# A change to a kernel

A Trainium2 kernel in raw Bass. Each change is traced through the code before it is run; then its result is given, and at the end why.

## The kernel

This version passes the check below.

~~~python
import concourse.bass as bass
from concourse import mybir
from contextlib import ExitStack
TABLES = 39
def build_tower(nc, dense_t, ids, tables, w1_fwd, w1_rev, b1, w2_t, b2, w_top1, b_top1, w_top2,
                b_top2, w_top3, y_out):
    F32, F32R, I32 = mybir.dt.float32, mybir.dt.float32r, mybir.dt.int32
    ALU = mybir.AluOpType
    ACT = mybir.ActivationFunctionType
    AX = mybir.AxisListType.X
    P = 128
    BATCH, FIELDS = ids.shape
    D = tables[0].shape[1]
    S = b1.shape[0]
    BLOCKS = BATCH // P
    TILES = 4
    STEPS_PER_BLOCK = D // TILES
    STEPS = BLOCKS * STEPS_PER_BLOCK
    LEAD = 2
    SHIFTS = (FIELDS + 1) // 2
    PAIRS = FIELDS * SHIFTS
    KS = P // FIELDS
    KR = KS * FIELDS
    KT = -(-SHIFTS // KS)
    k_rows = [min(KR, PAIRS - KR * t) for t in range(KT)]
    WIDE = FIELDS + SHIFTS - 1
    STEP_X0 = FIELDS * TILES
    NS = TILES * P
    PAIR = 2
    GM = 4
    KINDS = "AVAVAAVAAV"
    NG = len(KINDS)
    groups = [(g, min(GM, FIELDS - GM * g)) for g in range(NG)]
    V_GROUPS = [x for x in groups if KINDS[x[0]] == "V"]
    A_GROUPS = [x for x in groups if KINDS[x[0]] == "A"]
    NV, NA = len(V_GROUPS), len(A_GROUPS)
    V_OPS = sum(n for _, n in V_GROUPS)
    ADDS = NA - 2
    V_RING, A_RING = 2, 4
    assert (TILES * NV) % V_RING == 0 and (TILES * NA) % A_RING == 0
    assert KINDS[-1] == "V" and GM * NG >= FIELDS and all(n == GM for _, n in A_GROUPS)
    T_AT = 20
    STAGE_AT = T_AT - 3
    X0T_AT = T_AT + 2
    L1_AT = [11, 14, 18, 21, 25, 28, 32]
    PAIRS_AT = [at - 3 for at in L1_AT]
    RELU_AT = L1_AT[-1] + 1
    LO_AT = RELU_AT + 2
    P1_AT = 3
    FINISH_AT = [(2, 1), (2, 2), (2, 3), (3, 0), (3, 1)]
    HID1, HID2 = w_top1.shape[1], w_top2.shape[1]
    C1, C2 = HID1 // P, HID2 // P
    DENSE = dense_t.shape[0]
    ctx = ExitStack()
    with ctx:
        def sb(name, shape, dt=F32):
            return ctx.enter_context(nc.sbuf_tensor(name, shape, dt))
        def pb(name, shape):
            return ctx.enter_context(nc.psum_tensor(name, shape, F32))
        def sem(name):
            return ctx.enter_context(nc.semaphore(name))
        ids_sb = sb("ids_sb", [P, BLOCKS * FIELDS], I32)
        ids_blk = sb("ids_blk", [P, FIELDS], I32)
        rows = sb("rows", [P, FIELDS * D])
        x0 = sb("x0", [P, STEPS * STEP_X0])
        x0_step = sb("x0_step", [P, STEP_X0])
        x0_t = sb("x0_t", [PAIR * FIELDS, TILES // PAIR, P])
        scratch = nc.dram_tensor("x0_scratch", (WIDE, NS), F32, kind="Internal").ap()
        near = sb("near", [KR, NS])
        far = sb("far", [KR, KT, NS])
        pairs = sb("pairs", [KR, KT, NS])
        ident = sb("ident", [P, P])
        ones = sb("ones", [P, P])
        w1f = sb("w1f", [KR, KT, S])
        w1r = sb("w1r", [KR, KT, S])
        w1s = sb("w1s", [KR, KT, S])
        w2 = sb("w2", [S, FIELDS * S])
        w2_hi = sb("w2_hi", [S, FIELDS * S], F32R)
        w2_lo = sb("w2_lo", [S, FIELDS * S], F32R)
        b1c = sb("b1c", [S, 1])
        b2r = sb("b2r", [P, S])
        x1 = sb("x1", [S, NS])
        x1_hi = sb("x1_hi", [S, NS], F32R)
        x1_lo = sb("x1_lo", [S, NS], F32R)
        prod = sb("prod", [P, NA, GM * S])
        psum_g = sb("psum_g", [P, 2, GM * S])
        acc = sb("acc", [P, 2, 2 * S])
        fold = sb("fold", [P, GM * S])
        total = sb("total", [P, S])
        p1 = sb("p1", [S, STEPS * P])
        p2 = sb("p2", [P, STEPS * S])
        p1_t = sb("p1_t", [S, BATCH])
        p2_n = sb("p2_n", [P, BLOCKS, S])
        p2_t = sb("p2_t", [S, BATCH])
        dense = sb("dense", [DENSE, BATCH])
        wt1 = sb("wt1", [P, 2, HID1])
        wt1_dense = sb("wt1_dense", [DENSE, HID1])
        wt2 = sb("wt2", [P, C1, HID2])
        wt3 = sb("wt3", [P, C2])
        bt1 = sb("bt1", [P, C1])
        bt2 = sb("bt2", [P, C2])
        hid1 = sb("hid1", [P, C1, BATCH])
        hid2 = sb("hid2", [P, C2, BATCH])
        y_sb = sb("y_sb", [1, BATCH])
        yv = [pb(f"yv{i}", [P, GM * S]) for i in range(V_RING)]
        ya = [pb(f"ya{i}", [P, GM * S]) for i in range(A_RING)]
        x0_ps = pb("x0_ps", [PAIR * FIELDS, TILES // PAIR * P])
        x1_ps = pb("x1_ps", [P, NS])
        ids_in = sem("ids_in")
        w1_in = sem("w1_in")
        w2_in = sem("w2_in")
        bias_in = sem("bias_in")
        mlp_in = sem("mlp_in")
        ones_set = sem("ones_set")
        ident_set = sem("ident_set")
        ids_staged = sem("ids_staged")
        rows_in = sem("rows_in")
        x0_ready = sem("x0_ready")
        w1_fold = sem("w1_fold")
        w2_hi_set = sem("w2_hi_set")
        w2_lo_set = sem("w2_lo_set")
        x0_staged = sem("x0_staged")
        x0t_full = sem("x0t_full")
        x0t_set = sem("x0t_set")
        scratch_in = sem("scratch_in")
        factors_in = sem("factors_in")
        pairs_done = sem("pairs_done")
        l1_done = sem("l1_done")
        x1_done = sem("x1_done")
        hi_done = sem("hi_done")
        lo_done = sem("lo_done")
        p1_done = sem("p1_done")
        ya_full = sem("ya_full")
        yv_full = sem("yv_full")
        prod_done = sem("prod_done")
        added = sem("added")
        macs = sem("macs")
        fold_a = sem("fold_a")
        fold_b = sem("fold_b")
        fold_c = sem("fold_c")
        fold_d = sem("fold_d")
        p2_done = sem("p2_done")
        p_sums = sem("p_sums")
        p2t_full = sem("p2t_full")
        p2t_set = sem("p2t_set")
        h1_full = sem("h1_full")
        h1_set = sem("h1_set")
        h2_full = sem("h2_full")
        h2_set = sem("h2_set")
        y_full = sem("y_full")
        y_set = sem("y_set")
        y_stored = sem("y_stored")
        def x0_scalar(i, q, m):
            return x0[:, bass.ds(i * STEP_X0 + (m * TILES + q), 1)]
        def w2_cols(w, g, n):
            return w[:, GM * g * S:(GM * g + n) * S]
        block = ctx.enter_context(nc.Block())
        @block.sync
        def _(sp):
            sp.dma_start(ids_sb[:].rearrange("p (k f) -> p k f", f=FIELDS),
                         ids.rearrange("(k p) f -> p k f", p=P)).then_inc(ids_in, 16)
            full = KR * (KT - 1)
            for dst, src in ((w1f, w1_fwd), (w1r, w1_rev)):
                sp.dma_start(dst[:, 0:KT - 1, :],
                             src[0:full, :].rearrange("(t p) s -> p t s", p=KR)).then_inc(w1_in, 16)
                sp.dma_start(dst[0:k_rows[-1], KT - 1, :], src[full:PAIRS, :]).then_inc(w1_in, 16)
            sp.dma_start(b1c[:], b1.rearrange("(s a) -> s a", a=1)).then_inc(bias_in, 16)
            sp.dma_start(b2r[:], b2.partition_broadcast(P)).then_inc(bias_in, 16)
            sp.dma_start(w2[:], w2_t).then_inc(w2_in, 16)
            sp.dma_start(dense[:], dense_t).then_inc(mlp_in, 16)
            sp.dma_start(wt1[:], w_top1[0:2 * P, :].rearrange("(k p) n -> p k n", p=P)).then_inc(mlp_in, 16)
            sp.dma_start(wt1_dense[:], w_top1[2 * P:2 * P + DENSE, :]).then_inc(mlp_in, 16)
            sp.dma_start(wt2[:], w_top2.rearrange("(k p) n -> p k n", p=P)).then_inc(mlp_in, 16)
            sp.dma_start(wt3[:], w_top3).then_inc(mlp_in, 16)
            sp.dma_start(bt1[:], b_top1).then_inc(mlp_in, 16)
            sp.dma_start(bt2[:], b_top2).then_inc(mlp_in, 16)
            def spread_factors(i):
                sp.wait_ge(x0t_set, i + 1)
                for r in range(PAIR):
                    to = scratch.rearrange("f (j r b) -> f j r b", r=PAIR, b=P)[:, :, r, :]
                    of = x0_t[r * FIELDS:(r + 1) * FIELDS]
                    sp.dma_start(to[0:FIELDS], of).then_inc(scratch_in, 16)
                    sp.dma_start(to[FIELDS:WIDE], of[0:WIDE - FIELDS]).then_inc(scratch_in, 16)
                sp.wait_ge(scratch_in, (i + 1) * (32 * PAIR))
                if not (isinstance(i, int) and i == 0):
                    sp.wait_ge(l1_done, i)
                for j in range(KS):
                    part = slice(j * FIELDS, (j + 1) * FIELDS)
                    n = len(range(j, SHIFTS, KS))
                    src = bass.AP(scratch.tensor, j * NS, [[NS, FIELDS], [KS * NS, n], [1, NS]])
                    sp.dma_start(near[part, :], scratch[0:FIELDS, :]).then_inc(factors_in, 16)
                    sp.dma_start(far[part, 0:n, :], src).then_inc(factors_in, 16)
            spread_factors(0)
            with nc.sync.Fori(1, STEPS) as i:
                spread_factors(i)
            sp.wait_ge(y_set, 1)
            sp.dma_start(y_out.rearrange("b a -> a b"), y_sb[:]).then_inc(y_stored, 16)
            sp.wait_ge(y_stored, 16)
        @block.gpsimd
        def _(pool):
            def stage_ids(blk):
                nc.gpsimd.tensor_copy(ids_blk[:], ids_sb[:, bass.ds(blk * FIELDS, FIELDS)]).then_inc(ids_staged, 1)
                pool.wait_ge(ids_staged, blk + 1)
            def gather(fields):
                for f in fields:
                    nc.gpsimd.indirect_dma_start(
                        out=rows[:, f * D:(f + 1) * D], out_offset=None, in_=tables[f],
                        in_offset=bass.IndirectOffsetOnAxis(ap=ids_blk[:, f:f + 1], axis=0)).then_inc(rows_in, 16)
            def spread_x0(blk):
                pool.wait_ge(rows_in, (blk + 1) * (16 * FIELDS))
                n = STEPS_PER_BLOCK * STEP_X0
                nc.gpsimd.tensor_copy(
                    x0[:, bass.ds(blk * n, n)].rearrange("p (k f t) -> p k f t", k=STEPS_PER_BLOCK, t=TILES),
                    rows[:].rearrange("p (f k t) -> p k f t", k=STEPS_PER_BLOCK, t=TILES)
                ).then_inc(x0_ready, STEPS_PER_BLOCK)
            def add_tile(i, q, fields=()):
                tile = i * TILES + q
                out = psum_g[:, q % 2, :]
                for j in range(ADDS):
                    pool.wait_ge(prod_done, tile * NA + (j + 2))
                    if j == 0:
                        if not (isinstance(i, int) and i == 0 and q < 2):
                            pool.wait_ge(fold_a, tile - 1)
                        before = prod[:, 0, :]
                    else:
                        pool.wait_ge(added, tile * ADDS + j)
                        before = out
                    nc.gpsimd.tensor_tensor(out, before, prod[:, j + 1, :], ALU.add).then_inc(added, 1)
                    gather(fields[j::ADDS])
            def steps_and_block(steps, blk, fields):
                tiles, n = len(steps) * TILES, len(fields)
                for k, i in enumerate(steps):
                    for q in range(TILES):
                        at = k * TILES + q
                        add_tile(i, q, fields[at * n // tiles:(at + 1) * n // tiles])
                spread_x0(blk)
            pool.wait_ge(ids_in, 16)
            stage_ids(0)
            gather(range(FIELDS))
            nc.gpsimd.memset(ones[:], 1.0).then_inc(ones_set, 1)
            pool.wait_ge(ones_set, 1)
            nc.gpsimd.affine_select(out=ident[:], in_=ones[:], compare_op=ALU.is_equal, fill=0.0, base=0,
                                    pattern=[[-1, P]], channel_multiplier=1).then_inc(ident_set, 1)
            spread_x0(0)
            pool.wait_ge(x0_ready, STEPS_PER_BLOCK)
            stage_ids(1)
            gather(range(FIELDS // 2))
            steps_and_block(range(STEPS_PER_BLOCK - LEAD), 1, range(FIELDS // 2, FIELDS))
            with nc.gpsimd.Fori(2, BLOCKS) as blk:
                pool.wait_ge(x0_ready, blk * STEPS_PER_BLOCK)
                stage_ids(blk)
                first = blk * STEPS_PER_BLOCK - (STEPS_PER_BLOCK + LEAD)
                steps_and_block([first + k for k in range(STEPS_PER_BLOCK)], blk, range(FIELDS))
            with nc.gpsimd.Fori(STEPS - STEPS_PER_BLOCK - LEAD, STEPS) as i:
                for q in range(TILES):
                    add_tile(i, q)
        @block.tensor
        def _(pe):
            def transpose_x0(i):
                pe.wait_ge(x0_staged, i + 1)
                if not (isinstance(i, int) and i == 0):
                    pe.wait_ge(x0t_set, i)
                n = PAIR * FIELDS
                for j in range(TILES // PAIR):
                    last = nc.tensor.transpose(x0_ps[0:n, j * P:(j + 1) * P], x0_step[:, j * n:(j + 1) * n], ident[:])
                last.then_inc(x0t_full, 1)
            def layer1(i, t):
                pe.wait_ge(pairs_done, i * KT + (t + 1))
                if t == 0 and not (isinstance(i, int) and i == 0):
                    pe.wait_ge(x1_done, i)
                n = k_rows[t]
                last = nc.tensor.matmul(x1_ps[:], w1s[0:n, t, :], pairs[0:n, t, :],
                                        start=(t == 0), stop=(t == KT - 1))
                if t == KT - 1:
                    last.then_inc(l1_done, 1)
            def layer2(i, q, g, n):
                tile = i * TILES + q
                static = isinstance(i, int)
                if KINDS[g] == "V":
                    k = V_GROUPS.index((g, n))
                    if not (static and tile * NV + k < V_RING):
                        back = k - V_RING
                        done = sum(m for _, m in V_GROUPS[:back % NV + 1]) + (back // NV) * V_OPS
                        pe.wait_ge(macs, tile * V_OPS + done)
                    bank, full = yv[(q * NV + k) % V_RING], yv_full
                else:
                    k = A_GROUPS.index((g, n))
                    if not (static and tile * NA + k < A_RING):
                        pe.wait_ge(prod_done, tile * NA + (k - A_RING + 1))
                    bank, full = ya[(q * NA + k) % A_RING], ya_full
                out = bank[:, 0:n * S]
                hi, lo = x1_hi[:, q * P:(q + 1) * P], x1_lo[:, q * P:(q + 1) * P]
                nc.tensor.matmul(out, hi, w2_cols(w2_hi, g, n), start=True, stop=False)
                nc.tensor.matmul(out, hi, w2_cols(w2_lo, g, n), start=False, stop=False)
                nc.tensor.matmul(out, lo, w2_cols(w2_hi, g, n), start=False, stop=True).then_inc(full, 1)
            def step(i, ahead):
                for q in range(TILES):
                    if q == 0:
                        pe.wait_ge(lo_done, i * 2 + 1)
                    if q == TILES - 1:
                        pe.wait_ge(lo_done, i * 2 + 2)
                    for g, n in groups:
                        layer2(i, q, g, n)
                        at = q * NG + g
                        if ahead > 1 and at == T_AT:
                            transpose_x0(i + 2)
                        if ahead > 0 and at in L1_AT:
                            layer1(i + 1, L1_AT.index(at))
            pe.wait_ge(ident_set, 1)
            transpose_x0(0)
            transpose_x0(1)
            pe.wait_ge(w1_fold, 2)
            for t in range(KT):
                layer1(0, t)
            pe.wait_ge(w2_hi_set, 1)
            pe.wait_ge(w2_lo_set, 1)
            step(0, 2)
            with nc.tensor.Fori(1, STEPS - 2) as i:
                step(i, 2)
            step(STEPS - 2, 1)
            step(STEPS - 1, 0)
            pe.wait_ge(mlp_in, 16 * 7)
            pe.wait_ge(p_sums, 2)
            for k in range(BLOCKS):
                last = nc.tensor.transpose(x1_ps[:, k * P:(k + 1) * P], p2_n[:, k, :], ident[:])
            last.then_inc(p2t_full, 1)
            for c in range(C1):
                cols = slice(c * P, (c + 1) * P)
                nc.tensor.matmul(ya[c][:], wt1[:, 0, cols], p1_t[:], start=True, stop=False)
                nc.tensor.matmul(ya[c][:], wt1_dense[:, cols], dense[:], start=False, stop=False)
                pe.wait_ge(p2t_set, 1)
                nc.tensor.matmul(ya[c][:], wt1[:, 1, cols], p2_t[:], start=False, stop=True).then_inc(h1_full, 1)
            for k in range(C1):
                pe.wait_ge(h1_set, k + 1)
                for c in range(C2):
                    last = nc.tensor.matmul(yv[c][:], wt2[:, k, c * P:(c + 1) * P], hid1[:, k, :],
                                            start=(k == 0), stop=(k == C1 - 1))
                    if k == C1 - 1:
                        last.then_inc(h2_full, 1)
            for k in range(C2):
                pe.wait_ge(h2_set, k + 1)
                last = nc.tensor.matmul(x1_ps[0:1, :], wt3[:, k:k + 1], hid2[:, k, :],
                                        start=(k == 0), stop=(k == C2 - 1))
            last.then_inc(y_full, 1)
        @block.scalar
        def _(act):
            def stage_x0(i):
                act.wait_ge(x0_ready, i + 1)
                if not (isinstance(i, int) and i == 0):
                    act.wait_ge(x0t_full, i)
                nc.scalar.copy(x0_step[:].rearrange("p (t f) -> p f t", t=TILES),
                               x0[:, bass.ds(i * STEP_X0, STEP_X0)].rearrange("p (f t) -> p f t", t=TILES)
                               ).then_inc(x0_staged, 1)
            def copy_x0t(i):
                act.wait_ge(x0t_full, i + 1)
                if not (isinstance(i, int) and i == 0):
                    act.wait_ge(scratch_in, i * (32 * PAIR))
                    act.wait_ge(factors_in, i * (32 * KS))
                nc.scalar.copy(x0_t[:].rearrange("p j b -> p (j b)"), x0_ps[:]).then_inc(x0t_set, 1)
            def relu_x1(i):
                act.wait_ge(l1_done, i + 1)
                if not (isinstance(i, int) and i == 0):
                    act.wait_ge(lo_done, i * 2)
                    act.wait_ge(p1_done, i)
                nc.scalar.activation(x1[:], x1_ps[:], ACT.Relu, bias=b1c[:, 0:1]).then_inc(x1_done, 1)
            def split_hi(i, part):
                cols = slice(0, NS - P) if part == 0 else slice(NS - P, NS)
                act.wait_ge(x1_done, i + 1)
                if not (isinstance(i, int) and i == 0):
                    act.wait_ge(yv_full, i * (TILES * NV) - (NV if part == 0 else 0))
                nc.scalar.copy(x1_hi[:, cols], x1[:, cols]).then_inc(hi_done, 1)
            def products(i, q, k):
                g, n = A_GROUPS[k]
                tile = i * TILES + q
                act.wait_ge(ya_full, tile * NA + (k + 1))
                if not (isinstance(i, int) and tile == 0):
                    if k <= ADDS:
                        act.wait_ge(added, (tile - 1) * ADDS + max(k, 1))
                    else:
                        act.wait_ge(fold_a, tile)
                bank = ya[(q * NA + k) % A_RING]
                for j in range(n):
                    last = nc.scalar.activation(prod[:, k, j * S:(j + 1) * S], bank[:, j * S:(j + 1) * S],
                                                ACT.Copy, scale=x0_scalar(i, q, GM * g + j))
                last.then_inc(prod_done, 1)
            def step(i, ahead):
                for q in range(TILES):
                    for g, n in groups:
                        if KINDS[g] == "A":
                            products(i, q, A_GROUPS.index((g, n)))
                        at = q * NG + g
                        if ahead > 1 and at == STAGE_AT:
                            stage_x0(i + 2)
                        if ahead > 1 and at == X0T_AT:
                            copy_x0t(i + 2)
                        if ahead > 0 and at == RELU_AT:
                            relu_x1(i + 1)
                            split_hi(i + 1, 0)
                if ahead > 0:
                    split_hi(i + 1, 1)
            stage_x0(0)
            copy_x0t(0)
            stage_x0(1)
            copy_x0t(1)
            act.wait_ge(w2_in, 16)
            nc.scalar.copy(w2_hi[:], w2[:]).then_inc(w2_hi_set, 1)
            act.wait_ge(bias_in, 32)
            relu_x1(0)
            split_hi(0, 0)
            split_hi(0, 1)
            step(0, 2)
            with nc.scalar.Fori(1, STEPS - 2) as i:
                step(i, 2)
            step(STEPS - 2, 1)
            step(STEPS - 1, 0)
            act.wait_ge(p2t_full, 1)
            nc.scalar.copy(p2_t[:], x1_ps[:]).then_inc(p2t_set, 1)
            act.wait_ge(mlp_in, 16 * 7)
            for c in range(C1):
                act.wait_ge(h1_full, c + 1)
                nc.scalar.activation(hid1[:, c, :], ya[c][:], ACT.Relu, bias=bt1[:, c:c + 1]).then_inc(h1_set, 1)
            for c in range(C2):
                act.wait_ge(h2_full, c + 1)
                nc.scalar.activation(hid2[:, c, :], yv[c][:], ACT.Relu, bias=bt2[:, c:c + 1]).then_inc(h2_set, 1)
            act.wait_ge(y_full, 1)
            nc.scalar.copy(y_sb[:], x1_ps[0:1, :]).then_inc(y_set, 1)
        @block.vector
        def _(dve):
            def multiply_pairs(i, t):
                if t == 0:
                    dve.wait_ge(factors_in, i * (32 * KS) + 32 * KS)
                    if not (isinstance(i, int) and i == 0):
                        dve.wait_ge(l1_done, i)
                n = k_rows[t]
                nc.vector.tensor_tensor(pairs[0:n, t, :], near[0:n, :], far[0:n, t, :],
                                        ALU.mult).then_inc(pairs_done, 1)
            def split_lo(i, part):
                cols = slice(0, NS - P) if part == 0 else slice(NS - P, NS)
                dve.wait_ge(hi_done, i * 2 + (part + 1))
                nc.vector.tensor_tensor(x1_lo[:, cols], x1[:, cols], x1_hi[:, cols], ALU.subtract).then_inc(lo_done, 1)
            def sum_x1(i):
                dve.wait_ge(x1_done, i + 1)
                nc.vector.tensor_reduce(p1[:, bass.ds(i * P, P)], x1[:].rearrange("s (q b) -> s b q", b=P),
                                        AX, ALU.add).then_inc(p1_done, 1)
            def mac_group(i, q, k, first):
                g, n = V_GROUPS[k]
                tile = i * TILES + q
                dve.wait_ge(yv_full, tile * NV + (k + 1))
                bank = yv[(q * NV + k) % V_RING]
                for j in range(n):
                    op = sum(m for _, m in V_GROUPS[:k]) + j
                    half = acc[:, q % 2, (op % 2) * S:(op % 2 + 1) * S]
                    y = bank[:, j * S:(j + 1) * S]
                    x = x0_scalar(i, q, GM * g + j)
                    if op == 0:
                        nc.vector.scalar_tensor_tensor(out=half, in0=y, scalar=x, in1=b2r[:], op0=ALU.mult,
                                                       op1=ALU.add).then_inc(macs, 1)
                    elif op == 1:
                        nc.vector.tensor_scalar(half, y, x, None, ALU.mult).then_inc(macs, 1)
                    else:
                        dve.wait_ge(macs, tile * V_OPS + (op - 1))
                        nc.vector.scalar_tensor_tensor(out=half, in0=y, scalar=x, in1=half, op0=ALU.mult,
                                                       op1=ALU.add).then_inc(macs, 1)
                    if (k, j) in FINISH_AT and not (first and q == 0):
                        part = FINISH_AT.index((k, j))
                        if q > 0:
                            finish_tile(i, q - 1, part)
                        else:
                            finish_tile(i - 1, TILES - 1, part)
            def finish_tile(i, q, part):
                tile = i * TILES + q
                begun = isinstance(i, int) and tile == 0
                if part == 0:
                    dve.wait_ge(added, (tile + 1) * ADDS)
                    dve.wait_ge(prod_done, (tile + 1) * NA)
                    if not begun:
                        dve.wait_ge(fold_d, tile)
                    nc.vector.tensor_tensor(fold[:], psum_g[:, q % 2, :], prod[:, NA - 1, :], ALU.add).then_inc(fold_a, 1)
                if part == 1:
                    dve.wait_ge(fold_a, tile + 1)
                    nc.vector.tensor_tensor(fold[:, 0:2 * S], fold[:, 0:2 * S], fold[:, 2 * S:4 * S], ALU.add).then_inc(fold_b, 1)
                if part == 2:
                    dve.wait_ge(fold_b, tile + 1)
                    dve.wait_ge(macs, (tile + 1) * V_OPS)
                    nc.vector.tensor_tensor(fold[:, 0:2 * S], fold[:, 0:2 * S], acc[:, q % 2, :], ALU.add).then_inc(fold_c, 1)
                if part == 3:
                    dve.wait_ge(fold_c, tile + 1)
                    if not begun:
                        dve.wait_ge(p2_done, tile)
                    nc.vector.tensor_tensor(total[:], fold[:, 0:S], fold[:, S:2 * S], ALU.add).then_inc(fold_d, 1)
                if part == 4:
                    dve.wait_ge(fold_d, tile + 1)
                    out = p2[:, bass.ds(i * S, S)]
                    if q == 0:
                        nc.vector.tensor_scalar(out, total[:], 0.0, None, ALU.max).then_inc(p2_done, 1)
                    else:
                        dve.wait_ge(p2_done, tile)
                        nc.vector.scalar_tensor_tensor(out=out, in0=total[:], scalar=0.0, in1=out, op0=ALU.max,
                                                       op1=ALU.add).then_inc(p2_done, 1)
            def step(i, first, ahead):
                for q in range(TILES):
                    for g, n in groups:
                        if KINDS[g] == "V":
                            mac_group(i, q, V_GROUPS.index((g, n)), first)
                        at = q * NG + g
                        if at == P1_AT:
                            sum_x1(i)
                        if ahead > 0 and at in PAIRS_AT:
                            multiply_pairs(i + 1, PAIRS_AT.index(at))
                        if ahead > 0 and at == LO_AT:
                            split_lo(i + 1, 0)
                if ahead > 0:
                    split_lo(i + 1, 1)
            dve.wait_ge(w1_in, 16 * 4)
            nc.vector.tensor_tensor(w1s[:, 0:KT - 1, :], w1f[:, 0:KT - 1, :], w1r[:, 0:KT - 1, :],
                                    ALU.add).then_inc(w1_fold, 1)
            dve.wait_ge(w1_fold, 1)
            nc.vector.tensor_copy(w1s[0:FIELDS, 0, :], w1f[0:FIELDS, 0, :])
            nc.vector.tensor_tensor(w1s[0:k_rows[-1], KT - 1, :], w1f[0:k_rows[-1], KT - 1, :],
                                    w1r[0:k_rows[-1], KT - 1, :], ALU.add).then_inc(w1_fold, 1)
            dve.wait_ge(w2_hi_set, 1)
            nc.vector.tensor_tensor(w2_lo[:], w2[:], w2_hi[:], ALU.subtract).then_inc(w2_lo_set, 1)
            dve.wait_ge(bias_in, 32)
            for t in range(KT):
                multiply_pairs(0, t)
            split_lo(0, 0)
            split_lo(0, 1)
            step(0, True, 1)
            with nc.vector.Fori(1, STEPS - 1) as i:
                step(i, False, 1)
            step(STEPS - 1, False, 0)
            for part in range(len(FINISH_AT)):
                finish_tile(STEPS - 1, TILES - 1, part)
            dve.wait_ge(p1_done, STEPS)
            nc.vector.tensor_reduce(p1_t[:].rearrange("s (k b) -> s k b", b=P),
                                    p1[:].rearrange("s (k j b) -> s k b j", k=BLOCKS, b=P),
                                    AX, ALU.add).then_inc(p_sums, 1)
            dve.wait_ge(p2_done, STEPS * TILES)
            nc.vector.tensor_reduce(p2_n[:], p2[:].rearrange("p (k j s) -> p k s j", k=BLOCKS, s=S),
                                    AX, ALU.add).then_inc(p_sums, 1)
def kernel(**inputs):
    import numpy as np
    import concourse.bacc as bacc
    from concourse import mybir as mb
    from concourse.bass_utils import run_bass_kernel_spmd
    fields = TABLES
    shifts = (fields + 1) // 2
    m = np.tile(np.arange(fields), shifts)
    far = (m + np.repeat(np.arange(shifts), fields)) % fields
    w1 = np.asarray(inputs["L0_rec_W1"])
    def columns(a):
        return np.asarray(a).reshape(-1, 128).T
    arrays = {
        "dense_t": np.asarray(inputs["dense_ctx"]).T,
        "ids": inputs["ids"],
        **{f"tbl_{f}": inputs[f"tbl_{f}"] for f in range(fields)},
        "w1_fwd": w1[:, m, far].T,
        "w1_rev": w1[:, far, m].T,
        "b1": inputs["L0_rec_b1"],
        "w2_t": np.asarray(inputs["L0_rec_W2"]).transpose(1, 2, 0).reshape(128, -1),
        "b2": inputs["L0_rec_b2"],
        "w_top1": inputs["W_top1"], "b_top1": columns(inputs["b_top1"]),
        "w_top2": inputs["W_top2"], "b_top2": columns(inputs["b_top2"]),
        "w_top3": columns(inputs["W_top3"]),
    }
    arrays = {k: np.ascontiguousarray(a) for k, a in arrays.items()}
    batch = arrays["ids"].shape[0]
    nc = bacc.Bacc("TRN2", target_bir_lowering=False, num_devices=1)
    aps = {k: nc.dram_tensor(k, a.shape, mb.dt.from_np(a.dtype), kind="ExternalInput").ap() for k, a in arrays.items()}
    tables = [aps.pop(f"tbl_{f}") for f in range(fields)]
    y_out = nc.dram_tensor("y_out", (batch, 1), mb.dt.float32, kind="ExternalOutput").ap()
    build_tower(nc, tables=tables, y_out=y_out, **aps)
    result = run_bass_kernel_spmd(nc, [arrays], core_ids=[0])
    return result.results[0]["y_out"]
~~~

## The check

Each version is built for the chip and then run in the instruction-level simulator with its race detector on. The run must end, and the outputs must be finite and agree with the reference within bounds. A version can fail by a data race, a semaphore race, a deadlock, NaN or inf, wrong values, a read of memory that it has not written, or a refusal by the build. The simulator fills memory that was never written with NaN and refuses most reads of bytes that still belong to an earlier tile.

## Change 1, to the kernel above

~~~diff
--- before.py
+++ after.py
@@ -43,7 +43,7 @@
     STAGE_AT = T_AT - 3
     X0T_AT = T_AT + 2
     L1_AT = [11, 14, 18, 21, 25, 28, 32]
-    PAIRS_AT = [at - 3 for at in L1_AT]
+    PAIRS_AT = [at - 4 for at in L1_AT]
     RELU_AT = L1_AT[-1] + 1
     LO_AT = RELU_AT + 2
     P1_AT = 3
@@ -61,7 +61,7 @@
             return ctx.enter_context(nc.semaphore(name))
         ids_sb = sb("ids_sb", [P, BLOCKS * FIELDS], I32)
         ids_blk = sb("ids_blk", [P, FIELDS], I32)
-        rows = sb("rows", [P, FIELDS * D])
+        rows = sb("rows", [P, WIDE * D])
         x0 = sb("x0", [P, STEPS * STEP_X0])
         x0_step = sb("x0_step", [P, STEP_X0])
         x0_t = sb("x0_t", [PAIR * FIELDS, TILES // PAIR, P])
@@ -106,6 +106,7 @@
         ya = [pb(f"ya{i}", [P, GM * S]) for i in range(A_RING)]
         x0_ps = pb("x0_ps", [PAIR * FIELDS, TILES // PAIR * P])
         x1_ps = pb("x1_ps", [P, NS])
+        far0_banks = yv + ya
         ids_in = sem("ids_in")
         w1_in = sem("w1_in")
         w2_in = sem("w2_in")
@@ -119,6 +120,10 @@
         w1_fold = sem("w1_fold")
         w2_hi_set = sem("w2_hi_set")
         w2_lo_set = sem("w2_lo_set")
+        wrap_set = sem("wrap_set")
+        near0_full = sem("near0_full")
+        near0_set = sem("near0_set")
+        far0_full = sem("far0_full")
         x0_staged = sem("x0_staged")
         x0t_full = sem("x0t_full")
         x0t_set = sem("x0t_set")
@@ -175,22 +180,20 @@
             sp.dma_start(bt1[:], b_top1).then_inc(mlp_in, 16)
             sp.dma_start(bt2[:], b_top2).then_inc(mlp_in, 16)
             def spread_factors(i):
-                sp.wait_ge(x0t_set, i + 1)
+                sp.wait_ge(x0t_set, i)
                 for r in range(PAIR):
                     to = scratch.rearrange("f (j r b) -> f j r b", r=PAIR, b=P)[:, :, r, :]
                     of = x0_t[r * FIELDS:(r + 1) * FIELDS]
                     sp.dma_start(to[0:FIELDS], of).then_inc(scratch_in, 16)
                     sp.dma_start(to[FIELDS:WIDE], of[0:WIDE - FIELDS]).then_inc(scratch_in, 16)
-                sp.wait_ge(scratch_in, (i + 1) * (32 * PAIR))
-                if not (isinstance(i, int) and i == 0):
-                    sp.wait_ge(l1_done, i)
+                sp.wait_ge(scratch_in, i * (32 * PAIR))
+                sp.wait_ge(l1_done, i)
                 for j in range(KS):
                     part = slice(j * FIELDS, (j + 1) * FIELDS)
                     n = len(range(j, SHIFTS, KS))
                     src = bass.AP(scratch.tensor, j * NS, [[NS, FIELDS], [KS * NS, n], [1, NS]])
                     sp.dma_start(near[part, :], scratch[0:FIELDS, :]).then_inc(factors_in, 16)
                     sp.dma_start(far[part, 0:n, :], src).then_inc(factors_in, 16)
-            spread_factors(0)
             with nc.sync.Fori(1, STEPS) as i:
                 spread_factors(i)
             sp.wait_ge(y_set, 1)
@@ -211,7 +214,7 @@
                 n = STEPS_PER_BLOCK * STEP_X0
                 nc.gpsimd.tensor_copy(
                     x0[:, bass.ds(blk * n, n)].rearrange("p (k f t) -> p k f t", k=STEPS_PER_BLOCK, t=TILES),
-                    rows[:].rearrange("p (f k t) -> p k f t", k=STEPS_PER_BLOCK, t=TILES)
+                    rows[:, 0:FIELDS * D].rearrange("p (f k t) -> p k f t", k=STEPS_PER_BLOCK, t=TILES)
                 ).then_inc(x0_ready, STEPS_PER_BLOCK)
             def add_tile(i, q, fields=()):
                 tile = i * TILES + q
@@ -243,6 +246,8 @@
                                     pattern=[[-1, P]], channel_multiplier=1).then_inc(ident_set, 1)
             spread_x0(0)
             pool.wait_ge(x0_ready, STEPS_PER_BLOCK)
+            pool.wait_ge(x0_staged, 1)
+            pool.wait_ge(far0_full, KT)
             stage_ids(1)
             gather(range(FIELDS // 2))
             steps_and_block(range(STEPS_PER_BLOCK - LEAD), 1, range(FIELDS // 2, FIELDS))
@@ -256,10 +261,16 @@
                     add_tile(i, q)
         @block.tensor
         def _(pe):
+            def factor0(bank, shift, n):
+                spread = 0 if shift is None else D
+                for q in range(TILES):
+                    cols = bass.AP(rows, (shift or 0) * D + q, [[WIDE * D, P], [spread, n], [D, FIELDS]])
+                    last = nc.tensor.transpose(bank[0:n * FIELDS, q * P:(q + 1) * P], cols, ident[:])
+                return last
             def transpose_x0(i):
-                pe.wait_ge(x0_staged, i + 1)
-                if not (isinstance(i, int) and i == 0):
-                    pe.wait_ge(x0t_set, i)
+                pe.wait_ge(x0_staged, i)
+                if not (isinstance(i, int) and i == 1):
+                    pe.wait_ge(x0t_set, i - 1)
                 n = PAIR * FIELDS
                 for j in range(TILES // PAIR):
                     last = nc.tensor.transpose(x0_ps[0:n, j * P:(j + 1) * P], x0_step[:, j * n:(j + 1) * n], ident[:])
@@ -307,9 +318,16 @@
                         if ahead > 0 and at in L1_AT:
                             layer1(i + 1, L1_AT.index(at))
             pe.wait_ge(ident_set, 1)
-            transpose_x0(0)
+            pe.wait_ge(rows_in, 16 * FIELDS)
+            factor0(x1_ps, None, KS).then_inc(near0_full, 1)
+            pe.wait_ge(wrap_set, 1)
+            for t in range(KT):
+                if t >= len(far0_banks):
+                    pe.wait_ge(pairs_done, t - len(far0_banks) + 1)
+                factor0(far0_banks[t % len(far0_banks)], KS * t, k_rows[t] // FIELDS).then_inc(far0_full, 1)
             transpose_x0(1)
             pe.wait_ge(w1_fold, 2)
+            pe.wait_ge(near0_set, 1)
             for t in range(KT):
                 layer1(0, t)
             pe.wait_ge(w2_hi_set, 1)
@@ -345,17 +363,19 @@
         @block.scalar
         def _(act):
             def stage_x0(i):
-                act.wait_ge(x0_ready, i + 1)
-                if not (isinstance(i, int) and i == 0):
-                    act.wait_ge(x0t_full, i)
-                nc.scalar.copy(x0_step[:].rearrange("p (t f) -> p f t", t=TILES),
-                               x0[:, bass.ds(i * STEP_X0, STEP_X0)].rearrange("p (f t) -> p f t", t=TILES)
-                               ).then_inc(x0_staged, 1)
+                if isinstance(i, int) and i == 1:
+                    act.wait_ge(rows_in, 16 * FIELDS)
+                    of = rows[:, 0:FIELDS * D].rearrange("p (f d) -> p f d", d=D)[:, :, TILES:2 * TILES]
+                else:
+                    act.wait_ge(x0_ready, i + 1)
+                    act.wait_ge(x0t_full, i - 1)
+                    of = x0[:, bass.ds(i * STEP_X0, STEP_X0)].rearrange("p (f t) -> p f t", t=TILES)
+                nc.scalar.copy(x0_step[:].rearrange("p (t f) -> p f t", t=TILES), of).then_inc(x0_staged, 1)
             def copy_x0t(i):
-                act.wait_ge(x0t_full, i + 1)
-                if not (isinstance(i, int) and i == 0):
-                    act.wait_ge(scratch_in, i * (32 * PAIR))
-                    act.wait_ge(factors_in, i * (32 * KS))
+                act.wait_ge(x0t_full, i)
+                if not (isinstance(i, int) and i == 1):
+                    act.wait_ge(scratch_in, (i - 1) * (32 * PAIR))
+                    act.wait_ge(factors_in, (i - 1) * (32 * KS))
                 nc.scalar.copy(x0_t[:].rearrange("p j b -> p (j b)"), x0_ps[:]).then_inc(x0t_set, 1)
             def relu_x1(i):
                 act.wait_ge(l1_done, i + 1)
@@ -398,12 +418,12 @@
                             split_hi(i + 1, 0)
                 if ahead > 0:
                     split_hi(i + 1, 1)
-            stage_x0(0)
-            copy_x0t(0)
+            act.wait_ge(w2_in, 16)
+            nc.scalar.copy(w2_hi[:], w2[:]).then_inc(w2_hi_set, 1)
+            act.wait_ge(near0_full, 1)
+            nc.scalar.copy(near[:], x1_ps[0:KR, :]).then_inc(near0_set, 1)
             stage_x0(1)
             copy_x0t(1)
-            act.wait_ge(w2_in, 16)
-            nc.scalar.copy(w2_hi[:], w2[:]).then_inc(w2_hi_set, 1)
             act.wait_ge(bias_in, 32)
             relu_x1(0)
             split_hi(0, 0)
@@ -427,13 +447,18 @@
         @block.vector
         def _(dve):
             def multiply_pairs(i, t):
-                if t == 0:
-                    dve.wait_ge(factors_in, i * (32 * KS) + 32 * KS)
-                    if not (isinstance(i, int) and i == 0):
+                n = k_rows[t]
+                if isinstance(i, int) and i == 0:
+                    if t == 0:
+                        dve.wait_ge(near0_set, 1)
+                    dve.wait_ge(far0_full, t + 1)
+                    far_t = far0_banks[t % len(far0_banks)][0:n, :]
+                else:
+                    if t == 0:
+                        dve.wait_ge(factors_in, i * (32 * KS))
                         dve.wait_ge(l1_done, i)
-                n = k_rows[t]
-                nc.vector.tensor_tensor(pairs[0:n, t, :], near[0:n, :], far[0:n, t, :],
-                                        ALU.mult).then_inc(pairs_done, 1)
+                    far_t = far[0:n, t, :]
+                nc.vector.tensor_tensor(pairs[0:n, t, :], near[0:n, :], far_t, ALU.mult).then_inc(pairs_done, 1)
             def split_lo(i, part):
                 cols = slice(0, NS - P) if part == 0 else slice(NS - P, NS)
                 dve.wait_ge(hi_done, i * 2 + (part + 1))
@@ -521,6 +546,9 @@
             dve.wait_ge(w2_hi_set, 1)
             nc.vector.tensor_tensor(w2_lo[:], w2[:], w2_hi[:], ALU.subtract).then_inc(w2_lo_set, 1)
             dve.wait_ge(bias_in, 32)
+            dve.wait_ge(rows_in, 16 * (WIDE - FIELDS))
+            nc.vector.tensor_copy(rows[:, FIELDS * D:WIDE * D],
+                                  rows[:, 0:(WIDE - FIELDS) * D]).then_inc(wrap_set, 1)
             for t in range(KT):
                 multiply_pairs(0, t)
             split_lo(0, 0)
~~~

### Trace

1. The hunks in order.
- `PAIRS_AT` moves from 3 to 4 slots before `L1_AT`.
- `rows` grows from 39·D to `WIDE`·D columns.
- `far0_banks = yv + ya` names six existing PSUM banks.
- Four semaphores are new: `wrap_set`, `near0_full`, `near0_set`, `far0_full`.
- SP: `spread_factors(0)` is gone, and its waits on `x0t_set` and `scratch_in` shift by one.
- Pool: `spread_x0` reads a slice of `rows`, and two waits precede `stage_ids(1)`.
- PE: `factor0` transposes straight from `rows`, `transpose_x0(0)` is gone, and the prologue has new waits.
- ACT: `stage_x0` and `copy_x0t` are renumbered, step 1 is staged from `rows`, and `near` is filled from `x1_ps`.
- DVE: step 0 pairs read PSUM, and a wrap copy extends `rows` after a wait on `rows_in`.

2. Shapes. FIELDS = 39 and SHIFTS = 20, so WIDE = 58, KS = 3, KR = 117, PAIRS = 780 and KT = 7. `k_rows` is 117 six times, then 78. `factor0` for t reads field 3t + j + m. At t = 6, n = 2, so the highest field is 18 + 1 + 38 = 57, the last of 58. The near call uses a step of 0 over n = 3 and repeats the 39 fields. The offset `+ q` with q = 0..3 selects element d = q, which is step 0 in `(f k t)`. Every AP starts with one row step over 128 partitions. The values are right. Whether the builder takes a three-dimensional `in_` in `transpose` is not shown in the printed lines.

3. Banks. Each `factor0` fills [117, 512] fp32 ([78, 512] at t = 6), one 2 KiB bank, in four column pieces. t = 0..5 take yv0, yv1 and ya0..ya3. t = 6 reuses yv0 after `pe.wait_ge(pairs_done, 1)`, which follows the DVE read of that bank. `layer1(0, t)` waits for `pairs_done` up to 7, so `layer2(0, ...)` can write yv and ya without its own ring wait. `layer1(0, 0)` overwrites `x1_ps` only after `pe.wait_ge(near0_set, 1)`. The DVE multiply has one PSUM input, which the Trainium skill's PSUM page allows.

4. Do the renumbered counts match? The first `transpose_x0(1)` waits for `x0_staged` 1 and gives `x0t_full` 1. `copy_x0t(1)` waits for 1 and gives `x0t_set` 1. SP at i = 1 waits for 1, then adds 64 to `scratch_in`, waits for 64 and for `l1_done` 1, then adds 96 to `factors_in`. `multiply_pairs(1, 0)` waits for 96. At i = 2, `copy_x0t(2)` waits for `x0t_full` 2, `scratch_in` 64 and `factors_in` 96, and both x0_t and scratch are free by then. At i = STEPS-1 the waits are STEPS-1 and as many copies were made. The counts agree.

5. Can the prologue deadlock? ACT does the w2 copy, then needs `near0_full`, which PE gives after `ident_set` and `rows_in` 624. DVE needs `w1_in`, `w2_hi_set`, `bias_in` and `rows_in`, then gives `wrap_set`. PE's far loop follows, and DVE's multiplies feed t = 6. Pool waits for `x0_staged` 1 and `far0_full` 7, and neither needs anything Pool issues later. No cycle appears.

6. Are `rows` free before block 1's gathers? `far0_full` 7 covers the PE reads and, through `wrap_set`, the DVE wrap. `x0_staged` 1 covers ACT's read, and `x0_ready` 4 covers Pool's own. The write-after-read side is closed.

7. Is the wrap's input ready? Pool issues `gather(range(FIELDS))`, 39 indirect DMAs back to back, each `.then_inc(rows_in, 16)`, with no wait between them. DVE runs `dve.wait_ge(rows_in, 16 * (WIDE - FIELDS))`, that is 304 of an eventual 624, and then reads `rows[:, 0:19 * D]`. The intent is that gathers 0..18 have landed. The Trainium skill's DMA page says each of the 16 engines posts its own +1 and that DMAs in flight sharing one semaphore can fill each other's count. Gather 19's early engines can therefore supply units while gather 18 still has an engine outstanding, and the sum still reaches 304. The wait can be met by different sets of increments. Nothing else before the copy orders gathers 0..18: `w2_hi_set` comes from ACT's w2 copy, which waits only for an SP load, and `bias_in` comes from SP loads. PE and ACT wait for the full 624 and are sound, but they do not cover DVE. This is a semaphore race, and it carries an unordered read of `rows` with it.

8. Which waits left with the removed `stage_x0(0)`? It held `act.wait_ge(x0_ready, 1)`. `products(0, 0, 0)` reads `x0_scalar(0, 0, 0)` from `x0` as a scale, after a wait on `ya_full` 1 only. Pool writes `x0` block 0 in `spread_x0(0)`. The chain to `ya_full` runs through `ident_set` (before that write), `rows_in`, `wrap_set`, `far0_full`, `pairs_done`, `l1_done` and the splits. None follows `x0_ready`. ACT's first `x0_ready` wait is now `stage_x0(2)` at slot 17, after several products. DVE's `mac_group(0, 0, 0)` has the same gap, because its old path through `factors_in` is gone. So the Pool write and the first ACT and DVE reads of `x0` are unordered. This is a data race in its own right, though in time the copy probably finishes well before.

9. `PAIRS_AT` becomes [7, 10, 14, 17, 21, 24, 28], each before its `L1_AT`. The first multiply for step i+1 sits at slot 7 and waits for `factors_in` and `l1_done`, both given by work not dependent on DVE's later slots: SP's spread for i+1 was fed by the previous step's copy. `RELU_AT` and `LO_AT` do not change. This closes.

10. Space. `rows` grows by 19·D·4 bytes per partition. D and the hidden widths are not printed, so the total cannot be formed. PSUM stays at eight banks.

11. Weighing. Two faults stand. The 304 wait in the DVE prologue is met first, while 20 more gathers share the semaphore. The missing `x0_ready` order is met later, at step 0's first scaled reads, and would show as a data race if a detector took the gathers of one queue as ordered. The values would likely be right on an ordinary schedule. The forecast is a failure by semaphore race at the wait on `rows_in`, with a data race on `x0` as the nearest alternative.

Verdict before the run: it fails with a semaphore race (chance of passing: 7 in 100).

### Result

The version was refused by the build.

~~~text
AssertionError: matmul: the stationary operand (lhsT) lowers to [[928, 128], [0, 3], [16, 39]], which must be a [K, M] pattern with exactly one free dimension (got 3 dims including the partition dim); slice or rearrange lhsT so its free dims merge (the compiler back end: "RHS AP can only have one free dimension")
  line 600, in kernel: build_tower(nc, tables=tables, y_out=y_out, **aps)
  line 262, in build_tower: @block.tensor
  line 322, in _: factor0(x1_ps, None, KS).then_inc(near0_full, 1)
  line 268, in factor0: last = nc.tensor.transpose(bank[0:n * FIELDS, q * P:(q + 1) * P], cols, ident[:])
~~~

## Trying a fix

The message says that the stationary operand of `transpose` may have one free dimension, but `factor0` gives [0, 3] and [16, 39] after the partition dimension. The near call's repetition cannot merge. The far call would lower to [16, n] and [16, 39], windows that overlap, and fails alike. Both come from the change's `bass.AP(rows, ...)`. One transpose per window would start outputs at partitions 39 and 78, which are not column tile starts. So the windows must lie flat in SBUF first: DVE copies spread them, near into a new tile and far into `far`, idle until `l1_done` 1. Steps 7 and 8 hold as well: the wait for 304 must become 624, and ACT and DVE need an `x0_ready` wait before step 0's scaled reads.

~~~diff
--- before.py
+++ after.py
@@ -68,5 +68,7 @@
         scratch = nc.dram_tensor("x0_scratch", (WIDE, NS), F32, kind="Internal").ap()
         near = sb("near", [KR, NS])
-        far = sb("far", [KR, KT, NS])
+        far = sb("far", [P, KT, NS])
+        near_cols = sb("near_cols", [P, TILES, KR])
+        far_cols = far[:].rearrange("p t n -> p (t n)")[:, 0:TILES * PAIRS].rearrange("p (q c) -> p q c", q=TILES)
         pairs = sb("pairs", [KR, KT, NS])
         ident = sb("ident", [P, P])
@@ -262,9 +264,8 @@
         @block.tensor
         def _(pe):
-            def factor0(bank, shift, n):
-                spread = 0 if shift is None else D
+            def factor0(bank, cols, at, n):
                 for q in range(TILES):
-                    cols = bass.AP(rows, (shift or 0) * D + q, [[WIDE * D, P], [spread, n], [D, FIELDS]])
-                    last = nc.tensor.transpose(bank[0:n * FIELDS, q * P:(q + 1) * P], cols, ident[:])
+                    last = nc.tensor.transpose(bank[0:n * FIELDS, q * P:(q + 1) * P],
+                                               cols[:, q, at:at + n * FIELDS], ident[:])
                 return last
             def transpose_x0(i):
@@ -319,11 +320,11 @@
                             layer1(i + 1, L1_AT.index(at))
             pe.wait_ge(ident_set, 1)
-            pe.wait_ge(rows_in, 16 * FIELDS)
-            factor0(x1_ps, None, KS).then_inc(near0_full, 1)
             pe.wait_ge(wrap_set, 1)
+            factor0(x1_ps, near_cols, 0, KS).then_inc(near0_full, 1)
+            pe.wait_ge(wrap_set, 3)
             for t in range(KT):
                 if t >= len(far0_banks):
                     pe.wait_ge(pairs_done, t - len(far0_banks) + 1)
-                factor0(far0_banks[t % len(far0_banks)], KS * t, k_rows[t] // FIELDS).then_inc(far0_full, 1)
+                factor0(far0_banks[t % len(far0_banks)], far_cols, KR * t, k_rows[t] // FIELDS).then_inc(far0_full, 1)
             transpose_x0(1)
             pe.wait_ge(w1_fold, 2)
@@ -429,4 +430,5 @@
             split_hi(0, 0)
             split_hi(0, 1)
+            act.wait_ge(x0_ready, 1)
             step(0, 2)
             with nc.scalar.Fori(1, STEPS - 2) as i:
@@ -547,11 +549,19 @@
             nc.vector.tensor_tensor(w2_lo[:], w2[:], w2_hi[:], ALU.subtract).then_inc(w2_lo_set, 1)
             dve.wait_ge(bias_in, 32)
-            dve.wait_ge(rows_in, 16 * (WIDE - FIELDS))
+            dve.wait_ge(rows_in, 16 * FIELDS)
+            nc.vector.tensor_copy(near_cols[:].rearrange("p q (s m) -> p q s m", m=FIELDS),
+                                  bass.AP(rows, 0, [[WIDE * D, P], [1, TILES], [0, KS], [D, FIELDS]])
+                                  ).then_inc(wrap_set, 1)
             nc.vector.tensor_copy(rows[:, FIELDS * D:WIDE * D],
                                   rows[:, 0:(WIDE - FIELDS) * D]).then_inc(wrap_set, 1)
+            dve.wait_ge(wrap_set, 2)
+            nc.vector.tensor_copy(far_cols.rearrange("p q (s m) -> p q s m", m=FIELDS),
+                                  bass.AP(rows, 0, [[WIDE * D, P], [1, TILES], [D, SHIFTS], [D, FIELDS]])
+                                  ).then_inc(wrap_set, 1)
             for t in range(KT):
                 multiply_pairs(0, t)
             split_lo(0, 0)
             split_lo(0, 1)
+            dve.wait_ge(x0_ready, 1)
             step(0, True, 1)
             with nc.vector.Fori(1, STEPS - 1) as i:
~~~

Each transpose now reads one contiguous run of 117 or 78 columns. The far windows take 3120 of the 3584 elements of `far`, and the near tile adds 1872 bytes per partition. `far0_full` 7 now also covers the DVE reads of `rows`, and `l1_done` 1 protects `far`. The full 624 and the two `x0_ready` waits close steps 7 and 8. The risks left are SBUF space and the builder's view of the four-dimensional copies; both look small. Chance of passing: 82 in 100.

The patched version passed the check.

The run confirms that flat windows pass the build and that the patched order passes the check; the patched version was not run on a chip. The patch cures the fault. It gives up reading `rows` directly in the transposes, and makes DVE wait for all 39 gathers before the wrap. A separate buffer in place of `far` would also do, if space allows. No run tested the 624 wait or the two `x0_ready` waits alone.

## Why change 1 failed

The deciding rule comes from the build's message: outside `perf_mode=DoubleRow`, a stationary operand has one free dimension, so two free dimensions that both count more than 1 serve only where the outer step equals the inner step times the inner count. For windows of 39 fields at step 16 that would be 624, and the near call has 0 and the far calls 16. Before the change, `transpose_x0` read only the flat slice `x0_step[:, j * n:(j + 1) * n]`, which a ScalarE copy had already reordered, and the window pattern was left to SP's DMAs from `scratch`.

On a chip. The build refuses this version, so no program exists and nothing reaches a chip.

The trace in hindsight. Step 2 checked the values and bounds of `cols`, then wrote that whether the builder takes a three-dimensional `in_` is not shown, and dropped the question. The weighing in step 11 never took it up again. The rule itself is printed only in the message, but the hunk held the warning signs: a step of 0 beside a step of `D`, in an operand of TensorE, next to a `transpose_x0` that reads a flat slice. Step 10 called D unprinted; the message's 928 now gives 16.

The two faults forecast in steps 7 and 8 were never run, since the build stopped first. The Trainium skill's DMA page supports step 7's premise that DMAs in flight on one semaphore can fill each other's count. The patched version has neither: it waits for `16 * FIELDS` before the wrap copy, and adds `act.wait_ge(x0_ready, 1)` and `dve.wait_ge(x0_ready, 1)` before step 0.

To carry over. When a change feeds a transpose or matmul from a hand-built access pattern, write out the stationary operand's free dimensions and test whether they merge into one (outer step = inner step × inner count, where both counts exceed 1) before tracing any semaphores.
